# A change to a kernel

A Trainium2 kernel in raw Bass. Each change is traced through the code before it is run; then its result is given, and at the end why.

## The inputs

The reference program's inputs, by name, type and shape:

~~~text
x: float32 [2, 1024, 256]
ctx_1024: float32 [2, 77, 256]
mask_BxSxS2_bk1: bool [2, 1024, 77]
L0_attn_W_qkv: float32 [256, 3072]
L0_attn_W_o1: float32 [1024, 256]
L0_attn_W_o2: float32 [256, 256]
L0_attn_gamma: float32 [256]
L0_xattn_Wq: float32 [256, 256]
L0_xattn_bq: float32 [256]
L0_xattn_Wk: float32 [256, 256]
L0_xattn_bk: float32 [256]
L0_xattn_Wv: float32 [256, 256]
L0_xattn_bv: float32 [256]
L0_xattn_Wo: float32 [256, 256]
L0_xattn_bo: float32 [256]
L0_ffn_expert_sel: float32 [64, 256]
L0_ffn_keys: float32 [64, 256, 128]
L0_ffn_values: float32 [64, 128, 256]
~~~

## The kernel

This version passes the check below. Parts that the changes do not touch are left out, as marked.

~~~python
from contextlib import ExitStack
import numpy as np
import concourse.bass as bass
from concourse import mybir
F32 = mybir.dt.float32
F32R = mybir.dt.float32r
BF16 = mybir.dt.bfloat16
U32 = mybir.dt.uint32
I32 = mybir.dt.int32
U8 = mybir.dt.uint8
ALU = mybir.AluOpType
ACT = mybir.ActivationFunctionType
AX = mybir.AxisListType.X
P = 128
BATCH, SEQ, DIM = 2, 1024, 256
HEADS, DH = 16, 64
PAIRS = HEADS // 2
KT = DIM // P
TT = SEQ // P
HALF = 512
EPS = 1e-5
SK = 77
NEG = -3.0e38
DX = DIM // HEADS
CHUNK = 4
# ... lines 26 to 29 left out
def last_unit(half, m):
    return 2 * (CHUNK * (half + 1) - 1) + m
TILES_IN = BATCH * TT
# ... lines 33 to 41 stand in the diff
STEPS = UNITS + LAG
PROJ_AT = {1: 0, 3: 1, 5: 2, 7: 3, 11: 4, 15: 5}
XT_AT = {4: 0, 5: 1, 6: 2, 7: 3}
FIRST_PROJ_AT = {8: 0, 10: 1, 12: 2, 14: 3, 16: 4, 17: 5}
# ... lines 46 to 52 left out
def transpose_chunks():
    out, seen = [], {"dve": 0, "act": 0}
# ... lines 55 to 65 left out
def build_program(nc, t):
    ctx = ExitStack()
    with ctx:
        def sem(name):
            return ctx.enter_context(nc.semaphore(name))
        def sb_in(c, name, shape, dt=F32):
            return c.enter_context(nc.sbuf_tensor(name, shape, dt))
        ps = [ctx.enter_context(nc.psum_tensor(f"bank{i}", [P, HALF], F32)) for i in range(4, 8)]
        sc = ctx.enter_context(nc.psum_tensor("scores", [P, 4, HALF], F32))
        tb, ob, pj = ps[0:2], ps[2], ps[3]
        def proj_bank(j, first):
            return pj[:] if first or j in (0, 3) else sc[:, 2 * j - 1, :]
        ident = sb_in(ctx, "ident", [P, P])
# ... lines 79 to 81 left out
        mv = sb_in(ctx, "mv", [P, TT, 2])
        veps = sb_in(ctx, "veps", [P, TT])
        std = sb_in(ctx, "std", [P, TT])
        rstd = sb_in(ctx, "rstd", [P, TT])
# ... lines 86 to 113 left out
        ctx2 = ExitStack()
# ... lines 115 to 136 left out
        s_x1 = sem("s_x1"); s_st = sem("s_st")
        x1c = sb_in(ctx2, "x1c", [P, TT, DIM])
        maskc = sb_in(ctx2, "maskc", [P, TT, SK], U8)
        wx = sb_in(ctx2, "wx", [P, 4, KT, DIM])
        sel_w = sb_in(ctx2, "sel_w", [P, KT, EXPERTS])
        bqk = sb_in(ctx2, "bqk", [P, 2, KT])
# ... lines 143 to 167 stand in the diff
        qT = sb_in(m2, "qT", [P, KT, SEQ])
        sx = sb_in(m2, "sx", [P, SXBUFS, HEADS // 2, SK])
        mx = sb_in(m2, "mx", [P, 2, HEADS // 2])
        ptx = sb_in(m2, "ptx", [P, HEADS, HALF])
        kT = sb_in(m2, "kT", [P, KT, SK])
        kblk = sb_in(m2, "kblk", [P, KT, HEADS // 2, SK])
        itotal = sb_in(m2, "itotal", [P, 2, HALF])
        el = sb_in(m2, "el", [P, TT, EXPERTS])
        sel = sb_in(m2, "sel", [P, TT, EXPERTS])
# ... lines 177 to 219 stand in the diff
        s_kv = sem("s_kv"); s_kvd = sem("s_kvd")
        s_var2 = sem("s_var2"); s_std2 = sem("s_std2"); s_ln = sem("s_ln")
        s_tr2 = sem("s_tr2"); s_trv = sem("s_trv"); s_tra = sem("s_tra")
        s_q2 = sem("s_q2"); s_qd = sem("s_qd")
        s_sx = sem("s_sx"); s_mxx = sem("s_mxx"); s_sub = sem("s_sub"); s_ex = sem("s_ex")
        s_px = sem("s_px"); s_pxv = sem("s_pxv"); s_pxa = sem("s_pxa")
# ... lines 226 to 243 stand in the diff
        def pairs(eng, b, body):
            again = b < BATCH - 1
            with eng.Fori(0, PAIRS // 2 - 1) as it:
# ... lines 247 to 253 left out
        def evac_chunks(eng, name, PB, what, copy):
            for idx, (m, c, tiles, who, _) in enumerate(CHUNKS):
# ... lines 256 to 259 left out
                if m == "sums":
                    copy(inv_b[:], tb[idx % 2][:]).then_inc(s_ev[name], 1)
# ... lines 262 to 268 left out
        def taken(eng, name, b, u):
# ... lines 270 to 274 left out
            at = P * (i % CHUNK)
            dst = ptx[0:SK, 8 * m + 4 * j:8 * m + 4 * j + 4, at:at + P]
            src = tb[j][0:SK, :].rearrange("s (h q) -> s h q", h=4)
# ... lines 278 to 282 left out
        def _(sp):
# ... lines 284 to 288 left out
            def stack(PT, u):
                for which in range(2):
                    sp.wait_ge(s_lo, PT * 4 + 2 * (which + 1))
                    for hh in range(2):
                        for part in range(2):
                            rows = slice(64 * part + 32 * hh, 64 * part + 32 * hh + 32)
                            for buf, hl in ((qk_hi, 0), (qk_lo, 1)):
                                src = buf[rows, which, :].bitcast(F32)
                                if which == 0:
                                    at = 64 * hl + 32 * part
                                    sp.dma_start(stk[at:at + 32, u, hh, 0, :].bitcast(F32), src).then_inc(s_stk[u], 16)
                                else:
                                    for dup in range(2):
                                        at = 64 * dup + 32 * part
                                        sp.dma_start(stk[at:at + 32, u, hh, 1 + hl, :].bitcast(F32), src).then_inc(s_stk[u], 16)
# ... lines 304 to 318 left out
            for b in range(BATCH):
                def body(PB, pair, pair2, u, use, nxt, nxt2, first):
                    if nxt2:
                        sp.wait_ge(s_pj, (PB + 1) * 6)
                        load_w(pair2, u)
                    if nxt and first:
                        sp.wait_ge(s_rot, PB * 4 + 4)
# ... lines 326 to 338 stand in the diff
                sp.wait_ge(s_st, (b + 1) * 16)
# ... lines 340 to 372 stand in the diff
            def scale_wq(PT, u, use):
                pool.wait_ge(s_w[u], (use + 1) * 16)
                apart(pool)
                pool.tensor_scalar(wbuf[:, u, :, 0:P], wbuf[:, u, :, 0:P], DH ** -0.5, None, ALU.mult).then_inc(s_wq, 1)
            def rotate(PT):
                for j in range(4):
# ... lines 379 to 381 left out
                    pool.tensor_tensor(rot[:, j % 2], t1[:, j % 2], t2[:, j % 2], ALU.add).then_inc(s_rot, 1)
                    pool.wait_ge(s_rot, PT * 4 + j + 1)
                    pool.wait_ge(s_hi, PT * 4 + j + 1)
                    dst = slice(HALF * (j % 2), HALF * (j % 2 + 1))
                    pool.tensor_tensor(qk_lo[:, j // 2, dst], rot[:, j % 2], qk_hi[:, j // 2, dst].bitcast(F32),
                                       ALU.subtract).then_inc(s_lo, 1)
# ... lines 388 to 390 left out
            for b in range(BATCH):
                def body(PB, pair, pair2, u, use, nxt, nxt2, first):
                    if nxt:
                        rotate(PB + 1)
# ... lines 395 to 435 stand in the diff
                if j == 0:
                    pe.wait_ge(s_wq, PT + 1)
                    if first:
                        pe.wait_ge(s_xta, PT // PAIRS * 2 + 2)
                        pe.wait_ge(s_xtv, PT // PAIRS * 2 + 2)
# ... lines 441 to 452 left out
                else:
                    for i in range(4):
                        tt = 4 * (j - 4) + i
# ... lines 456 to 522 left out
            for b in range(BATCH):
                def body(PB, pair, pair2, u, use, nxt, nxt2, first):
                    at = FIRST_PROJ_AT if first else PROJ_AT
# ... lines 526 to 554 left out
                if b < BATCH - 1:
                    pe.wait_ge(s_v, (b + 1) * (2 * PAIRS) + 2)
                pe.wait_ge(s_ot, (b + 1) * (2 * PAIRS))
# ... lines 558 to 572 left out
                outputs(0)
                hidden_T(1, 1)
# ... lines 575 to 592 stand in the diff
                    for k in range(KT):
                        pe.matmul(tb[0][:, SK * m:SK * (m + 1)], wx[:, 1, k, P * m:P * (m + 1)], ctxT[:, k, :], start=k == 0, stop=k == KT - 1)
# ... lines 595 to 601 stand in the diff
                    for m in range(KT):
                        for k in range(KT):
# ... lines 604 to 649 left out
                for u in range(UX + LAG):
# ... lines 651 to 654 left out
                    if u in HEADS_OUT_AT:
                        head_out(*HEADS_OUT_AT[u], ob, pj)
                pe.wait_ge(s_sub, b * UX + UX)
# ... lines 658 to 691 stand in the diff
            def tile_keys(n, s):
                pe.wait_ge(s_xg, n + 1)
# ... lines 694 to 697 left out
            def tile_values(n, s):
                pe.wait_ge(s_h, n + 1)
                pe.matmul(sc[:, 2 + s % 2, 0:DIM], hT[:, s % 2, :], vsel[:, s % 2, :],
                          start=True, stop=True).then_inc(s_f2, 1)
# ... lines 702 to 718 left out
        def _(act):
            def exps(PB, n):
# ... lines 721 to 726 left out
                src = sc[:, 2 * (n % 2):2 * (n % 2) + 2, :].rearrange("p a b -> p (a b)")[:, 0:w]
# ... lines 728 to 750 left out
            for b in range(BATCH):
                def body(PB, pair, pair2, u, use, nxt, nxt2, first):
                    at = FIRST_PROJ_AT if first else PROJ_AT
# ... lines 754 to 769 left out
                def relu(c, m):
                    act.wait_ge(s_h1, b * 4 + 2 * c + m + 1)
                    act.activation(h1T[:, m, HALF * c:HALF * (c + 1)], sc[:, 2 * c + m, :], ACT.Relu).then_inc(s_h1a, 1)
# ... lines 773 to 778 left out
            def ln_and_transposes(b, k):
                act.wait_ge(s_var2, b * 2 + k)
                act.activation(std[:], veps[:], ACT.Sqrt).then_inc(s_std2, 1)
# ... lines 782 to 788 stand in the diff
                        act.wait_ge(s_sub, b * UX + u + 1)
# ... lines 790 to 794 left out
                act.activation(el[:], ob[:].rearrange("p (t e) -> p t e", t=TT), ACT.Exp, scale=-1.0).then_inc(s_el, 1)
            act.wait_ge(s_map, 1)
            act.wait_ge(s_keys, 16 * BATCH)
            def keys_of(n, s):
# ... lines 799 to 805 stand in the diff
                for i in range(8):
                    tile_in(it * 8 + i, i)
                    keys_of(it * 8 + (i + 1), i + 1)
            for n in range(MOE_TILES - 8, MOE_TILES):
# ... lines 810 to 815 stand in the diff
            def link(ins):
# ... lines 817 to 820 left out
            def ln_stats(src, tiles=range(TT)):
# ... lines 822 to 827 left out
                dve.tensor_scalar(veps[:], mv[:, :, 1], EPS, None, ALU.add).then_inc(s_var, 1)
# ... lines 829 to 838 left out
            def rope(PT, j, first):
# ... lines 840 to 842 left out
                cols = slice(HALF * (j % 2), HALF * (j % 2 + 1))
# ... lines 844 to 847 left out
            def row_max(PB, n):
# ... lines 849 to 851 left out
                src = sc[:, 2 * (n % 2):2 * (n % 2) + 2, :].rearrange("p a b -> p (a b)")[:, 0:w]
# ... lines 853 to 858 left out
            def out_T(PB, pair, g):
# ... lines 860 to 862 left out
                dst = oT[:, bass.ds(pair, 1), HALF * g:HALF * (g + 1)].rearrange("p o s -> p (o s)")
# ... lines 864 to 874 left out
            for b in range(BATCH):
                def body(PB, pair, pair2, u, use, nxt, nxt2, first):
                    at = FIRST_PROJ_AT if first else PROJ_AT
# ... lines 878 to 908 left out
                for h in range(2):
# ... lines 910 to 922 left out
                    last = dve.tensor_tensor(xb[:, half, :], xb[:, half, :], on[:, half], ALU.add)
                last.then_inc(s_x1, 1)
            steps = [0]
# ... lines 926 to 934 stand in the diff
                for i in range(TT):
                    last = dve.bn_aggr(mv[:, i, :], stats[:, i, :])
                then(last, b)
# ... lines 938 to 947 stand in the diff
                    dve.wait_ge(s_tr2, b * 8 + 4 * (k - 1) + 2 * h + 1)
# ... lines 949 to 965 stand in the diff
                dve.wait_ge(s_kv, b + 1)
# ... lines 967 to 977 left out
                for n in range(4):
                    h, m = n // 2, n % 2
                    dve.wait_ge(s_q2, b * 4 + n + 1)
                    dve.tensor_scalar(qT[:, m, HALF * h:HALF * (h + 1)], q_bank[n][:], bqk[:, 0, m:m + 1], DX ** -0.5,
                                      ALU.add, ALU.mult).then_inc(s_qd, 1)
                def score_max(u):
                    m = u % 2
                    dve.wait_ge(s_sx, b * UX + u + 1)
                    dve.tensor_reduce(mx[:, m, :].rearrange("p (j h) -> p j h", j=2),
                                      sc[:, 2 * m:2 * m + 2, 0:4 * SK].rearrange("p j (h k) -> p j h k", h=4),
                                      axis=AX, op=ALU.max).then_inc(s_mxx, 1)
                def score_shift(u):
# ... lines 990 to 993 left out
                    dve.tensor_tensor(sx[:, u % SXBUFS].rearrange("p (j h) k -> p j h k", j=2),
                                      sc[:, 2 * m:2 * m + 2, 0:4 * SK].rearrange("p j (h k) -> p j h k", h=4),
                                      mx[:, m, :].rearrange("p (j h) -> p j h", j=2).unsqueeze(3).to_broadcast([P, 2, 4, SK]),
                                      ALU.subtract).then_inc(s_sub, 1)
                def normalised(n, out, total):
# ... lines 999 to 1002 left out
                    dve.tensor_tensor(oTc[:, m, HALF * h:HALF * (h + 1)], out[:], itotal[:, n % 2], ALU.mult).then_inc(s_ovd, 1)
# ... lines 1004 to 1012 left out
                for i in range(4):
# ... lines 1014 to 1025 stand in the diff
                then(dve.reciprocal(sel[:], el[:]), b)
                for i in range(TT):
                    last = dve.max(top[:, i, :], sel[:, i, :])
                then(last, b)
# ... lines 1030 to 1054 stand in the diff
                ins.then_inc(s_md, 1)
# ... lines 1056 to 1085 stand in the diff
                e = dve.value_load(etile[0:1, bass.ds(n, 1)], min_val=0, max_val=EXPERTS - 1)
# ... lines 1087 to 1117 stand in the diff
    cos, sin = np.cos(ang).T.astype(np.float32), np.sin(ang).T.astype(np.float32)
# ... lines 1119 to 1136 stand in the diff
def layout(inputs):
    a = {k: np.asarray(v) for k, v in inputs.items()}
# ... lines 1139 to 1157 left out
def make(nc, arrays):
    t = {}
# ... lines 1160 to 1168 stand in the diff
    import concourse.bacc as bacc
    from concourse.bass_utils import run_bass_kernel_spmd
# ... lines 1171 to 1173 left out
    result = run_bass_kernel_spmd(nc, [{"in_" + k: v for k, v in arrays.items()}], core_ids=[0])
    return result.results[0]["out"].reshape(BATCH, SEQ, DIM)
~~~

## The check

Each version is built for the chip and then run in the instruction-level simulator with its race detector on. The run must end, and the outputs must be finite and agree with the reference within bounds. A version can fail by a data race, a semaphore race, a deadlock, NaN or inf, wrong values, a read of memory that it has not written, or a refusal by the build. The simulator fills memory that was never written with NaN and refuses most reads of bytes that still belong to an earlier tile. The race detector takes semaphore waits and drains, with what follows from them, as order. Queue order serves between TensorE's matmuls and transposes, except in the row-tile case below; on another engine it does not order a compute instruction's write after an earlier compute instruction's read, whatever the distance. It also counts as data races, when nothing orders them, two engines on one PSUM bank and 32-partition quadrant, reads included; two matmuls from different row tiles of one tiling mode into one bank and quadrant; and two Pool instructions in which different Q7 cores both read or both write the same 16 partitions, the cores being counted from each operand's start partition. A wait on an engine's compute instruction covers its earlier compute instructions. Most reads of SBUF or PSUM bytes last written under another tensor's name are refused, padding included.

## Change 1, to the kernel above

~~~diff
--- before.py
+++ after.py
@@ -33,9 +33,12 @@
 EXPERTS, TOPK = 64, 4
 NOTES = TT * TOPK
 HID = 128
-PLACES = BATCH * SEQ
 MOE_TILES = BATCH * SEQ * TOPK // P + EXPERTS
 RING = 8
+GROUP = 4
+ROW = DIM + 8
+ENTRIES = TILES_IN * TOPK
+ASSIGNED = BATCH * SEQ * TOPK
 UNITS = 2 * TT
 PROBS = 3
 LAG = 2
@@ -143,25 +146,24 @@
         bvo = sb_in(ctx2, "bvo", [P, 2, DIM])
         ctxT = sb_in(ctx2, "ctxT", [P, KT, SK])
         headm = sb_in(ctx2, "headm", [P, HEADS // 2])
-        x3 = sb_in(ctx2, "x3", [P, TT, DIM])
+        x3 = sb_in(ctx2, "x3", [P, TT, ROW])
         vz = sb_in(ctx2, "vz", [SK, HEADS, 2 * DX])
         onez = sb_in(ctx2, "onez", [SK, 2, 2 * DX])
         macc = sb_in(ctx2, "macc", [P, EXPERTS], BF16)
         tri_b = sb_in(ctx2, "tri_b", [P, P], BF16)
         ones_b = sb_in(ctx2, "ones_b", [P, P], BF16)
         iota_e = sb_in(ctx2, "iota_e", [P, EXPERTS])
-        tokid = sb_in(ctx2, "tokid", [P, TILES_IN])
+        tok4 = sb_in(ctx2, "tok4", [P, TILES_IN])
+        place_c = sb_in(ctx2, "place_c", [EXPERTS, 4, EXPERTS], BF16)
         x2 = sb_in(ctx2, "x2", [P, TILES_IN, DIM])
         keys = sb_in(ctx2, "keys", [P, EXPERTS, KT * HID])
         chose = sb_in(ctx2, "chose", [P, TILES_IN * TOPK, EXPERTS], BF16)
         expert = sb_in(ctx2, "expert", [P, TILES_IN * TOPK])
-        rank = sb_in(ctx2, "rank", [P, TILES_IN * TOPK])
         gate = sb_in(ctx2, "gate", [P, TILES_IN * TOPK])
-        rowidx = sb_in(ctx2, "rowidx", [P, MOE_TILES], U32)
-        etile = sb_in(ctx2, "etile", [P, MOE_TILES], I32)
-        yslot = sb_in(ctx2, "yslot", [P, TILES_IN * TOPK], U32)
-        slots = sb_in(ctx2, "slots", [P, NOTES], U32)
-        tokens = sb_in(ctx2, "tokens", [P, TT])
+        slots = sb_in(ctx2, "slots", [P, ENTRIES], U32)
+        tiles_b = sb_in(ctx2, "tiles_b", [EXPERTS, BATCH, P], BF16)
+        tiles_i = sb_in(ctx2, "tiles_i", [EXPERTS, 2, P], I32)
+        edge = sb_in(ctx2, "edge", [P, 2, EXPERTS])
         m2 = ExitStack()
         mbias = sb_in(m2, "mbias", [P, TT, SK], BF16)
         xTc = sb_in(m2, "xTc", [P, KT, SEQ])
@@ -177,43 +179,34 @@
         top = sb_in(m2, "top", [P, TT, 8])
         topi = sb_in(m2, "topi", [P, TT, 8], U32)
         mch = sb_in(m2, "mch", [P, TT, EXPERTS], BF16)
-        msum = sb_in(m2, "msum", [P, EXPERTS])
-        slotf = sb_in(m2, "slotf", [P, NOTES])
-        zeros = sb_in(m2, "zeros", [P, EXPERTS * PLACES // P])
+        place = sb_in(m2, "place", [P, TT, EXPERTS])
         m2.close()
         q_bank = [ob, pj, tb[0], tb[1]]
         oTc = xTc
+        xln = ptx[:, 4:8, :].rearrange("p a b -> p (a b)").rearrange("p (t d) -> p t d", t=TT)
         prod = ptx[:, 0:NOTES * EXPERTS // HALF, :].rearrange("p a b -> p (a b)").rearrange("p (n e) -> p n e", n=NOTES)
         m3 = ExitStack()
         vals = sb_in(m3, "vals", [P, EXPERTS, DIM])
-        prod3 = x1c[:, :, :].rearrange("p t d -> p (t d)").rearrange("p (n e) -> p n e", n=NOTES)
+        yin = vals[:, :, :].rearrange("p e d -> p (e d)").rearrange("p (t j d) -> p t j d", t=TILES_IN, j=TOPK)
         iota_t = sb_in(m3, "iota_t", [EXPERTS, MOE_TILES])
-        iota_pt = sb_in(m3, "iota_pt", [P, MOE_TILES])
         iota_ee = sb_in(m3, "iota_ee", [EXPERTS, P])
-        cnt = sb_in(m3, "cnt", [EXPERTS, P])
-        cnti = sb_in(m3, "cnti", [EXPERTS, 2, P], I32)
-        tiles_f = sb_in(m3, "tiles_f", [EXPERTS, P])
-        tiles_b = sb_in(m3, "tiles_b", [EXPERTS, P], BF16)
-        first = sb_in(m3, "first", [EXPERTS, P])
-        first_b = sb_in(m3, "first_b", [P, EXPERTS])
-        after = sb_in(m3, "after", [EXPERTS, 1])
-        begun = sb_in(m3, "begun", [EXPERTS, 2, MOE_TILES])
+        iota_j = sb_in(m3, "iota_j", [P, GROUP, TOPK])
+        begin_end = sb_in(m3, "begin_end", [EXPERTS, 4])
         owner = sb_in(m3, "owner", [EXPERTS, MOE_TILES])
-        blockf = sb_in(m3, "blockf", [EXPERTS, P])
-        block_i = sb_in(m3, "block_i", [MOE_TILES, 1], U32)
-        table_t = sb_in(m3, "table_t", [MOE_TILES, P])
-        ybase = sb_in(m3, "ybase", [P, TILES_IN * TOPK])
-        idxb = sb_in(m3, "idxb", [P, 2, RING], U32)
+        etile = sb_in(m3, "etile", [P, MOE_TILES], I32)
+        etile_f = sb_in(m3, "etile_f", [P, MOE_TILES])
+        mine = sb_in(m3, "mine", [P, GROUP, TOPK])
+        which = sb_in(m3, "which", [P, GROUP])
+        dest = sb_in(m3, "dest", [P, 2 * RING], U32)
         xin = x3
         xgT = sb_in(m3, "xgT", [P, 2, KT * P])
         ksel = sb_in(m3, "ksel", [P, 4, KT * HID])
         vsel = sb_in(m3, "vsel", [P, 2, DIM])
         hT = sb_in(m3, "hT", [P, 2, P])
-        ysb = sb_in(m3, "ysb", [P, 4, DIM])
+        ysb = x1c
         m3.close()
         ctx2.close()
         s_c2 = sem("s_c2")
-        s_zr = sem("s_zr"); s_zero = sem("s_zero")
         s_keys = sem("s_keys"); s_vals = sem("s_vals")
         s_x1c = sem("s_x1c"); s_mask = sem("s_mask"); s_ctx = sem("s_ctx")
         s_cd = sem("s_cd")
@@ -226,18 +219,20 @@
         s_ov = sem("s_ov"); s_tot = sem("s_tot"); s_ovd = sem("s_ovd")
         s_bo = sem("s_bo"); s_wox = sem("s_wox"); s_x2 = sem("s_x2")
         s_lg = sem("s_lg"); s_el = sem("s_el")
+        s_fill = sem("s_fill")
+        s_cnt = sem("s_cnt"); s_tiles = sem("s_tiles"); s_edge = sem("s_edge")
         s_mch = sem("s_mch"); s_rk = sem("s_rk"); s_slot = sem("s_slot")
-        s_x3d = sem("s_x3d"); s_scat = sem("s_scat")
-        s_c3 = sem("s_c3")
+        s_scat = sem("s_scat")
+        s_c3 = sem("s_c3"); s_own = sem("s_own")
         s_md = sem("s_md")
         s_m = sem("s_m"); s_mv = sem("s_mv"); s_map = sem("s_map")
-        s_blk = sem("s_blk"); s_tab = sem("s_tab")
-        s_idx = sem("s_idx"); s_g = [sem(f"s_g{i}") for i in range(RING)]
+        s_ld = [sem(f"s_ld{i}") for i in range(RING)]
         s_t3 = sem("s_t3"); s_xg = sem("s_xg")
+        s_dst = sem("s_dst"); s_dj = sem("s_dj")
         s_f1 = sem("s_f1"); s_h = sem("s_h"); s_f2 = sem("s_f2"); s_y = sem("s_y")
-        s_ys = [sem(f"s_ys{i}") for i in range(4)]
-        s_cg = [sem(f"s_cg{i}") for i in range(RING)]
-        s_comb = sem("s_comb"); s_out = sem("s_out")
+        s_ys = [sem(f"s_ys{i}") for i in range(RING)]
+        s_yin = [sem(f"s_yin{i}") for i in range(TILES_IN)]
+        s_acc = sem("s_acc"); s_comb = sem("s_comb"); s_out = sem("s_out")
         block = ctx.enter_context(nc.Block())
         def apart(eng):
             eng.sem_inc(s_apart, 1)
@@ -326,13 +321,15 @@
                         load([(xn, x_of(b + 1))], s_x)
                     if nxt:
                         stack(PB + 1, 1 - u)
+                    sp.dma_start(t["xs"][bass.ts(PB, MOE_TILES // (BATCH * PAIRS) * P), :].rearrange("(n p) c -> p n c", p=P),
+                                 t["blank"]).then_inc(s_fill, 16)
                 pairs(sp, b, body)
                 if b == BATCH - 1:
                     sp.wait_ge(s_exp, BATCH * PAIRS * UNITS)
                     apart(sp)
                     load([(wx[:], t["wx"]), (sel_w[:], t["sel_w"]), (bqk[:], t["bqk"]), (bvo[:], t["bvo"]),
                           (headm[:], t["headm"]), (tri_b[:], t["tri_b"]), (ones_b[:], t["ones_b"]), (iota_e[:], t["iota_e"]),
-                          (tokid[:], t["tokid"])], s_c2)
+                          (tok4[:], t["tok4"]), (place_c[:], t["place_c"])], s_c2)
                     load_sequence(0)
                 sp.wait_ge(s_x1, b + 1)
                 sp.dma_start(t["x1"][b].rearrange("(t p) d -> p t d", p=P), xb[:]).then_inc(s_st, 16)
@@ -340,33 +337,30 @@
                 apart(sp)
                 if b < BATCH - 1:
                     load([(xb[:], x_of(b + 1))], s_xr)
-            sp.wait_ge(s_zr, 1)
-            sp.dma_start(t["table"].rearrange("(p n) o -> p (n o)", p=P), zeros[:]).then_inc(s_zero, 16)
             for b in range(BATCH):
                 load([(keys[:, EXPERTS // BATCH * b:EXPERTS // BATCH * (b + 1), :],
                        t["keys"][:, EXPERTS // BATCH * b:EXPERTS // BATCH * (b + 1), :])], s_keys)
                 if b >= 1:
                     sp.wait_ge(s_x2, b)
                     load_sequence(b)
-                sp.wait_ge(s_ln, b * 2 + 2)
-                sp.dma_start(t["x3"][b].rearrange("(t p) d -> p t d", p=P), x3[:]).then_inc(s_x3d, 16)
-                sp.wait_ge(s_x3d, b * 16 + 16)
-                apart(sp)
             sp.wait_ge(s_slot, BATCH + 1)
-            sp.wait_ge(s_x3d, 16 * BATCH)
-            for dst, src in ((iota_t[:], t["iota_t"]), (iota_pt[:], t["iota_pt"]), (iota_ee[:], t["iota_ee"])):
+            for dst, src in ((iota_t[:], t["iota_t"]), (iota_ee[:], t["iota_ee"]), (iota_j[:], t["iota_j"])):
                 sp.dma_start(dst, src).then_inc(s_c3, 16)
             sp.dma_start(vals[:], t["vals"]).then_inc(s_vals, 16)
-            with sp.Fori(0, MOE_TILES // 4) as it:
-                for i in range(4):
-                    sp.wait_ge(s_y, it * 4 + (i + 1))
-                    sp.dma_start(t["yg"][bass.ts(it * 4 + i, P), :], ysb[:, i, :]).then_inc(s_ys[i], 16)
-            with sp.Fori(0, TILES_IN) as tt:
-                sp.wait_ge(s_comb, tt * TOPK + (TOPK + RING))
-                sp.dma_start(t["out"][bass.ts(tt, P), :], x2[:, bass.ds(tt, 1), :].rearrange("p o d -> p (o d)")).then_inc(s_out, 16)
+            sp.wait_ge(s_scat, 16 * ENTRIES)
+            def load_tile(n):
+                sp.dma_start(xin[:, n % RING, :], t["xs"][P * n:P * (n + 1), :]).then_inc(s_ld[n % RING], 16)
+            for n in range(MOE_TILES):
+                if n >= RING:
+                    sp.wait_ge(s_t3, n - RING + 1)
+                    sp.wait_ge(s_dst, (n - RING) // GROUP + 1)
+                load_tile(n)
+            sp.wait_ge(s_f2, MOE_TILES)
+            for s in range(RING):
+                sp.wait_ge(s_ys[s], 16 * (MOE_TILES // RING))
+            for i in range(TILES_IN):
+                sp.dma_start(yin[:, i], t["yg"][ASSIGNED // TILES_IN * i:ASSIGNED // TILES_IN * (i + 1), :].rearrange("(p j) d -> p j d", j=TOPK)).then_inc(s_yin[i], 16)
             sp.wait_ge(s_out, 16 * TILES_IN)
-            for i in range(4):
-                sp.wait_ge(s_ys[i], 16 * (MOE_TILES // 4))
             sp.wait_ge(s_st, 16 * BATCH)
         @block.gpsimd
         def _(pool):
@@ -395,41 +389,25 @@
                     if nxt2:
                         scale_wq(PB + 2, u, use + 1)
                 pairs(pool, b, body)
-            pool.wait_ge(s_st, 16 * BATCH)
-            pool.memset(zeros[:], 0.0).then_inc(s_zr, 1)
-            with pool.Fori(0, BATCH) as b:
+            for b in range(BATCH):
                 pool.wait_ge(s_ln, b * 2 + 1)
+                pool.wait_ge(s_c2, 16 * 10)
                 apart(pool)
                 pool.tensor_tensor(x1c[:], x1c[:], bvo[:, 1, :].unsqueeze(1).to_broadcast([P, TT, DIM]), ALU.add).then_inc(s_bo, 1)
-                pool.wait_ge(s_zero, 16)
+                pool.wait_ge(s_fill, 16 * BATCH * PAIRS)
                 pool.wait_ge(s_slot, b + 2)
-                apart(pool)
                 for i in range(NOTES):
-                    pool.indirect_dma_start(t["table"], bass.IndirectOffsetOnAxis(ap=slots[:, i:i + 1], axis=0),
-                                            tokens[:, i // TOPK:i // TOPK + 1], None).then_inc(s_scat, 16)
-                pool.wait_ge(s_scat, b * (16 * NOTES) + 16 * NOTES)
-            pool.wait_ge(s_scat, 16 * TILES_IN * TOPK)
-            pool.wait_ge(s_x3d, 16 * BATCH)
-            pool.wait_ge(s_blk, 1)
-            pool.indirect_dma_start(table_t[:], None, t["table"].rearrange("(n p) o -> n (p o)", p=P),
-                                    bass.IndirectOffsetOnAxis(ap=block_i[:], axis=0)).then_inc(s_tab, 16)
-            pool.wait_ge(s_map, 1)
-            def gather_ring(n, u, indices, src, free, arrived):
-                pool.tensor_copy(idxb[:, u], indices[:, bass.ts(n, RING)]).then_inc(s_idx, 1)
-                pool.wait_ge(s_idx, n + 1 + (MOE_TILES // RING if src is t["yg"] else 0))
-                for i in range(RING):
-                    if i % 4 == 0:
-                        pool.wait_ge(free, n * RING + i + 4)
-                        apart(pool)
-                    pool.indirect_dma_start(xin[:, i, :], None, src, bass.IndirectOffsetOnAxis(ap=idxb[:, u, i:i + 1], axis=0)).then_inc(arrived[i], 16)
-            with pool.Fori(0, MOE_TILES // (2 * RING)) as it:
-                for u in range(2):
-                    gather_ring(it * 2 + u, u, rowidx, t["x3"].rearrange("c n d -> (c n) d"), s_t3, s_g)
-            for i in range(4):
-                pool.wait_ge(s_ys[i], 16 * (MOE_TILES // 4))
-            with pool.Fori(0, TILES_IN * TOPK // (2 * RING)) as it:
-                for u in range(2):
-                    gather_ring(it * 2 + u, u, yslot, t["yg"], s_comb, s_cg)
+                    c = b * NOTES + i
+                    pool.indirect_dma_start(t["xs"], bass.IndirectOffsetOnAxis(ap=slots[:, c:c + 1], axis=0),
+                                            x3[:, i // TOPK, :], None).then_inc(s_scat, 16)
+            def scatter_rows(n, s):
+                if s % GROUP == 0:
+                    pool.wait_ge(s_dst, n // GROUP + 1)
+                pool.wait_ge(s_y, n + 1)
+                pool.indirect_dma_start(t["yg"], bass.IndirectOffsetOnAxis(ap=dest[:, s:s + 1], axis=0), ysb[:, s % RING, :], None,
+                                        bounds_check=ASSIGNED - 1, oob_is_err=False).then_inc(s_ys[s % RING], 16)
+            for n in range(MOE_TILES):
+                scatter_rows(n, n % (2 * RING))
         @block.tensor
         def _(pe):
             def proj(PT, u, j, first):
@@ -575,18 +553,18 @@
                 outputs(1)
                 if b < BATCH - 1:
                     pe.wait_ge(s_x1, b + 1)
-            pe.wait_ge(s_c2, 16 * 9)
-            def transpose_sequence(b, k):
+            pe.wait_ge(s_c2, 16 * 10)
+            def transpose_sequence(b, k, src):
                 pe.wait_ge(s_ln, b * 2 + k)
                 for h in range(2):
                     for kt in range(KT):
                         for i in range(CHUNK):
                             last = pe.transpose(sc[:, 2 * h + kt, P * i:P * (i + 1)],
-                                                x3[:, CHUNK * h + i, P * kt:P * (kt + 1)], ident[:])
+                                                src[:, CHUNK * h + i, P * kt:P * (kt + 1)], ident[:])
                         last.then_inc(s_tr2, 1)
                 pe.wait_ge(s_trv, b * 4 + 2 * k)
                 pe.wait_ge(s_tra, b * 4 + 2 * k)
-            with pe.Fori(0, BATCH) as b:
+            for b in range(BATCH):
                 pe.wait_ge(s_slot, b + 1)
                 pe.wait_ge(s_ctx, b * 16 + 16)
                 for m in range(KT):
@@ -595,7 +573,7 @@
                 for k in range(KT):
                     last = pe.matmul(tb[1][0:SK, 0:DIM], ctxT[:, k, :], wx[:, 2, k, :], start=k == 0, stop=k == KT - 1)
                 last.then_inc(s_kv, 1)
-                transpose_sequence(b, 1)
+                transpose_sequence(b, 1, xln)
                 for h in range(2):
                     if h == 1:
                         pe.wait_ge(s_kvd, b + 1)
@@ -658,34 +636,47 @@
                 project(0)
                 head_out(1, 1, tb[0], tb[1])
                 project(1)
-                transpose_sequence(b, 2)
+                transpose_sequence(b, 2, x3)
                 for i in range(TT):
                     for k in range(KT):
                         last = pe.matmul(ob[:, EXPERTS * i:EXPERTS * (i + 1)], xTc[:, k, P * i:P * (i + 1)], sel_w[:, k, :],
                                          start=k == 0, stop=k == KT - 1)
                 last.then_inc(s_lg, 1)
                 pe.wait_ge(s_mch, b + 1)
-                for i in range(TT):
+                seen = [mch[:, i, :] for i in range(TT)] + ([macc[:]] if b else [])
+                for i, m in enumerate(seen):
+                    last = pe.matmul(tb[0][0:EXPERTS, 0:P], m, ones_b[:], start=i == 0, stop=i == len(seen) - 1)
+                last.then_inc(s_cnt, 1)
+                def ranks(i):
                     out = pj[:, EXPERTS * i:EXPERTS * (i + 1)]
                     pe.matmul(out, tri_b[:], mch[:, i, :], start=True, stop=False)
                     for j in range(i):
                         pe.matmul(out, ones_b[:], mch[:, j, :], start=False, stop=False)
-                    last = pe.matmul(out, ones_b[:], macc[:], start=False, stop=True)
-                last.then_inc(s_rk, 1)
-            pe.wait_ge(s_slot, BATCH + 1)
-            pe.matmul(tb[0][0:EXPERTS, 0:P], macc[:], ones_b[:], start=True, stop=True).then_inc(s_m, 1)
-            pe.wait_ge(s_mv, 1)
-            pe.matmul(tb[1][0:EXPERTS, 0:P], tri_b[0:EXPERTS, 0:EXPERTS], tiles_b[:], start=True, stop=True)
-            pe.matmul(ob[:, 0:EXPERTS], tiles_b[:], tri_b[0:EXPERTS, 0:EXPERTS], start=True, stop=True).then_inc(s_m, 1)
-            pe.wait_ge(s_mv, 2)
-            pe.matmul(sc[:, 0, 0:P], owner[:], blockf[:], start=True, stop=True)
+                    if b:
+                        pe.matmul(out, ones_b[:], macc[:], start=False, stop=False)
+                for i in range(TT):
+                    ranks(i)
+                pe.wait_ge(s_tiles, b + 1)
+                if b:
+                    edges = tb[1]
+                    pe.matmul(edges[:, 0:EXPERTS], tiles_b[:, 0, :], place_c[:, 1, :], start=True, stop=True)
+                    pe.matmul(edges[:, EXPERTS:2 * EXPERTS], tiles_b[:, 0, :], place_c[:, 2, :], start=True, stop=False)
+                    pe.matmul(edges[:, EXPERTS:2 * EXPERTS], tiles_b[:, 1, :], place_c[:, 0, :], start=False, stop=True).then_inc(s_edge, 1)
+                pe.matmul(pj[:].rearrange("p (t e) -> p t e", t=TT), tiles_b[:, 0, :],
+                          place_c[:, 0, :].unsqueeze(1).to_broadcast([EXPERTS, TT, EXPERTS]), start=False, stop=True).then_inc(s_rk, 1)
+            ends = ob[0:EXPERTS, 0:4]
+            strict, incl, ones = tri_b[0:EXPERTS, 0:EXPERTS], place_c[:, 3, :], ones_b[0:EXPERTS, 0:EXPERTS]
+            pe.matmul(ends[:, 0:1], strict, tiles_b[:, 0, 0:1], start=True, stop=True)
+            pe.matmul(ends[:, 1:2], incl, tiles_b[:, 0, 0:1], start=True, stop=True)
+            for c, upto in ((2, strict), (3, incl)):
+                pe.matmul(ends[:, c:c + 1], ones, tiles_b[:, 0, 0:1], start=True, stop=False)
+                last = pe.matmul(ends[:, c:c + 1], upto, tiles_b[:, 1, 0:1], start=False, stop=True)
+            last.then_inc(s_m, 1)
+            pe.wait_ge(s_own, 1)
             pe.matmul(sc[:, 1, 0:MOE_TILES], iota_ee[:], owner[:], start=True, stop=True).then_inc(s_m, 1)
-            pe.wait_ge(s_tab, 16)
-            pe.transpose(sc[:, 2, 0:MOE_TILES], table_t[:], ident[:]).then_inc(s_m, 1)
-            pe.sem_inc(s_t3, RING)
             pe.wait_ge(s_map, 1)
             def tile_T(n, s, use):
-                pe.wait_ge(s_g[s % RING], use * 16 + 16)
+                pe.wait_ge(s_ld[s % RING], use * 16 + 16)
                 for k in range(KT):
                     last = pe.transpose(tb[s % 2][:, P * k:P * (k + 1)], xin[:, s % RING, P * k:P * (k + 1)], ident[:])
                 last.then_inc(s_t3, 1)
@@ -782,7 +773,7 @@
                 for h in range(2):
                     act.wait_ge(s_tr2, b * 8 + 4 * (k - 1) + 2 * h + 2)
                     act.activation(xTc[:, 1, HALF * h:HALF * (h + 1)], sc[:, 2 * h + 1, :], ACT.Copy).then_inc(s_tra, 1)
-            with act.Fori(0, BATCH) as b:
+            for b in range(BATCH):
                 ln_and_transposes(b, 1)
                 for u in range(UX + LAG):
                     if u < UX:
@@ -799,7 +790,7 @@
                 e = act.value_load(etile[0:1, bass.ds(n, 1)], min_val=0, max_val=EXPERTS - 1)
                 act.activation(ksel[:, s % 4, :], keys[:, bass.ds(e, 1), :].rearrange("p o d -> p (o d)"), ACT.Copy)
             def tile_in(n, s):
-                act.wait_ge(s_t3, n + RING + 1)
+                act.wait_ge(s_t3, n + 1)
                 act.activation(xgT[:, s % 2, :], tb[s % 2][:, 0:KT * P], ACT.Copy).then_inc(s_xg, 1)
             keys_of(0, 0)
             with act.Fori(0, MOE_TILES // 8 - 1) as it:
@@ -810,6 +801,9 @@
                 tile_in(n, n)
                 if n + 1 < MOE_TILES:
                     keys_of(n + 1, n + 1)
+            for i in range(TILES_IN):
+                act.wait_ge(s_comb, i + 1)
+                act.dma_start(t["out"][P * i:P * (i + 1), :], x2[:, i, :]).then_inc(s_out, 16)
         @block.vector
         def _(dve):
             chain = [0]
@@ -926,9 +920,9 @@
             def then(ins, b):
                 steps[0] += 1
                 ins.then_inc(s_cd, 1)
-                dve.wait_ge(s_cd, b * CHAIN_PER_SEQUENCE + steps[0])
+                dve.wait_ge(s_cd, steps[0])
                 apart(dve)
-            def layer_norm(b, k, src):
+            def layer_norm(b, k, src, dst):
                 for i in range(TT):
                     last = dve.bn_stats(stats[:, i, :], src(i))
                 then(last, b)
@@ -938,10 +932,12 @@
                 dve.tensor_scalar(veps[:], mv[:, :, 1], EPS, None, ALU.add).then_inc(s_var2, 1)
                 dve.wait_ge(s_std2, b * 2 + k)
                 then(dve.reciprocal(rstd[:], std[:]), b)
-                dve.wait_ge(s_st, 16 * BATCH)
-                apart(dve)
+                if k == 1 and b == 0:
+                    dve.wait_ge(s_st, 16 * BATCH)
+                if k == 2 and b >= 1:
+                    dve.wait_ge(s_scat, b * (16 * NOTES))
                 for i in range(TT):
-                    last = dve.tensor_scalar(x3[:, i, :], src(i), mv[:, i, 0:1], rstd[:, i:i + 1], ALU.subtract, ALU.mult)
+                    last = dve.tensor_scalar(dst(i), src(i), mv[:, i, 0:1], rstd[:, i:i + 1], ALU.subtract, ALU.mult)
                 last.then_inc(s_ln, 1)
             def transposes_out(b, k):
                 for h in range(2):
@@ -949,17 +945,17 @@
                     dve.tensor_copy(xTc[:, 0, HALF * h:HALF * (h + 1)], sc[:, 2 * h, :]).then_inc(s_trv, 1)
             dve.wait_ge(s_x1, BATCH)
             apart(dve)
-            dve.wait_ge(s_c2, 16 * 9)
+            dve.wait_ge(s_c2, 16 * 10)
             dve.memset(vz[:], 0.0)
             for odd in range(2):
                 dve.memset(onez[:, odd, DX * odd:DX * (odd + 1)], 1.0)
                 dve.memset(onez[:, odd, DX * (1 - odd):DX * (2 - odd)], 0.0)
+            dve.memset(x3[:, :, DIM + 1 + TOPK:ROW], 0.0)
             dve.memset(macc[:], 0.0).then_inc(s_slot, 1)
-            with dve.Fori(0, BATCH) as b:
-                steps[0] = 0
+            for b in range(BATCH):
                 dve.wait_ge(s_x1c, b * 16 + 16)
                 apart(dve)
-                layer_norm(b, 1, lambda i: x1c[:, i, :])
+                layer_norm(b, 1, lambda i: x1c[:, i, :], lambda i: xln[:, i, :])
                 dve.wait_ge(s_mask, b * 16 + 16)
                 dve.tensor_scalar(mbias[:], maskc[:], NEG, None, ALU.mult)
                 transposes_out(b, 1)
@@ -1014,12 +1010,12 @@
                     if i == 2:
                         normalised(3, tb[0], tb[1])
                     dve.wait_ge(s_wox, b * 2 + i // 2 + 1)
-                    last = dve.tensor_tensor(x2[:, bass.ds(b * TT + 2 * i, 2), :], sc[:, i, :].rearrange("p (t d) -> p t d", t=2),
+                    last = dve.tensor_tensor(x2[:, b * TT + 2 * i:b * TT + 2 * i + 2, :], sc[:, i, :].rearrange("p (t d) -> p t d", t=2),
                                              x1c[:, 2 * i:2 * i + 2, :], ALU.add)
                 last.then_inc(s_x2, 1)
                 dve.wait_ge(s_x2, b + 1)
                 apart(dve)
-                layer_norm(b, 2, lambda i: x2[:, bass.ds(b * TT + i, 1), :].rearrange("p o d -> p (o d)"))
+                layer_norm(b, 2, lambda i: x2[:, b * TT + i, :], lambda i: x3[:, i, 0:DIM])
                 transposes_out(b, 2)
                 dve.wait_ge(s_el, b + 1)
                 then(dve.tensor_scalar(el[:], el[:], 1.0, None, ALU.add), b)
@@ -1030,25 +1026,42 @@
                 for i in range(TT):
                     last = dve.max_index(topi[:, i, :], top[:, i, :], sel[:, i, :])
                 then(last, b)
-                cols = bass.ts(b, NOTES)
+                cols = slice(NOTES * b, NOTES * (b + 1))
                 dve.tensor_copy(gate[:, cols].rearrange("p (t j) -> p t j", t=TT), top[:, :, 0:TOPK])
                 then(dve.tensor_copy(expert[:, cols].rearrange("p (t j) -> p t j", t=TT), topi[:, :, 0:TOPK]), b)
                 then(dve.tensor_tensor(chose[:, cols, :], iota_e[:, :].unsqueeze(1).to_broadcast([P, NOTES, EXPERTS]),
                                        expert[:, cols].unsqueeze(2).to_broadcast([P, NOTES, EXPERTS]), ALU.is_equal), b)
                 with nc.allow_low_precision(reason="sums of zeros and ones, exact in bfloat16"):
                     dve.tensor_reduce(mch[:], chose[:, cols, :].rearrange("p (t j) e -> p t e j", t=TT), axis=AX, op=ALU.add).then_inc(s_mch, 1)
-                dve.wait_ge(s_rk, b + 1)
+                if b == 0:
+                    with nc.allow_low_precision(reason="counts of at most eight, exact in bfloat16"):
+                        dve.tensor_reduce(macc[:], mch[:].rearrange("p t e -> p e t"), axis=AX, op=ALU.add)
+                dve.tensor_copy(x3[:, :, DIM:DIM + 1].rearrange("p t o -> p (t o)"), tok4[:, TT * b:TT * (b + 1)])
+                dve.tensor_copy(x3[:, :, DIM + 1:DIM + 1 + TOPK], expert[:, cols].rearrange("p (t j) -> p t j", t=TT))
+                dve.wait_ge(s_cnt, b + 1)
+                then(dve.tensor_scalar(tiles_i[:, 0], tb[0][0:EXPERTS, 0:P], float(P - 1), None, ALU.add), b)
+                then(dve.tensor_scalar(tiles_i[:, 1], tiles_i[:, 0], P.bit_length() - 1, None, ALU.arith_shift_right), b)
+                if b == 0:
+                    dve.tensor_copy(tiles_b[:, 0], tiles_i[:, 1]).then_inc(s_tiles, 1)
+                    dve.wait_ge(s_rk, b + 1)
+                    at = lambda i: pj[:, EXPERTS * i:EXPERTS * (i + 1)]
+                else:
+                    dve.tensor_tensor(tiles_b[:, 1], tiles_i[:, 1], tiles_b[:, 0], ALU.subtract).then_inc(s_tiles, 1)
+                    dve.wait_ge(s_edge, 1)
+                    then(dve.tensor_copy(edge[:], tb[1][:, 0:2 * EXPERTS].rearrange("p (c e) -> p c e", c=2)), b)
+                    dve.wait_ge(s_rk, b + 1)
+                    ranks = pj[:].rearrange("p (t e) -> p t e", t=TT)
+                    wide = lambda c: edge[:, c, :].unsqueeze(1).to_broadcast([P, TT, EXPERTS])
+                    then(dve.tensor_tensor(place[:], ranks, wide(0), ALU.is_ge), b)
+                    then(dve.tensor_tensor(place[:], place[:], wide(1), ALU.mult), b)
+                    then(dve.tensor_tensor(place[:], ranks, place[:], ALU.add), b)
+                    at = lambda i: place[:, i, :]
                 for i in range(TT):
-                    last = dve.tensor_tensor(prod[:, TOPK * i:TOPK * (i + 1), :], chose[:, bass.ds(b * NOTES + TOPK * i, TOPK), :],
-                                             pj[:, EXPERTS * i:EXPERTS * (i + 1)].unsqueeze(1).to_broadcast([P, TOPK, EXPERTS]), ALU.mult)
+                    last = dve.tensor_tensor(prod[:, TOPK * i:TOPK * (i + 1), :], chose[:, b * NOTES + TOPK * i:b * NOTES + TOPK * (i + 1), :],
+                                             at(i).unsqueeze(1).to_broadcast([P, TOPK, EXPERTS]), ALU.mult)
                 then(last, b)
-                dve.tensor_reduce(msum[:], mch[:].rearrange("p t e -> p e t"), axis=AX, op=ALU.add)
-                then(dve.tensor_reduce(rank[:, cols], prod[:], axis=AX, op=ALU.add), b)
-                dve.tensor_tensor(macc[:], macc[:], msum[:], ALU.add)
-                then(dve.scalar_tensor_tensor(slotf[:], expert[:, cols], float(PLACES), rank[:, cols], ALU.mult, ALU.add), b)
-                dve.tensor_copy(tokens[:], tokid[:, bass.ts(b, TT)])
-                dve.tensor_copy(slots[:], slotf[:]).then_inc(s_slot, 1)
-            assert steps[0] == CHAIN_PER_SEQUENCE, steps
+                with nc.allow_low_precision(reason="one whole number below 2**24 and zeros, exact"):
+                    dve.tensor_reduce(slots[:, cols], prod[:], axis=AX, op=ALU.add).then_inc(s_slot, 1)
             made = [0]
             def do(ins):
                 made[0] += 1
@@ -1056,30 +1069,14 @@
                 dve.wait_ge(s_md, made[0])
             dve.wait_ge(s_c3, 16 * 3)
             dve.wait_ge(s_m, 1)
-            do(dve.tensor_copy(cnt[:], tb[0][0:EXPERTS, 0:P]))
-            do(dve.tensor_scalar(cnti[:, 0], cnt[:], float(P - 1), None, ALU.add))
-            do(dve.tensor_scalar(cnti[:, 1], cnti[:, 0], P.bit_length() - 1, None, ALU.arith_shift_right))
-            dve.tensor_copy(tiles_f[:], cnti[:, 1])
-            dve.tensor_copy(tiles_b[:], cnti[:, 1]).then_inc(s_mv, 1)
+            do(dve.tensor_copy(begin_end[:], ob[0:EXPERTS, 0:4]))
+            do(dve.tensor_scalar(owner[:], iota_t[:], begin_end[:, 1:2], None, ALU.is_ge))
+            do(dve.scalar_tensor_tensor(owner[:], iota_t[:], begin_end[:, 0:1], owner[:], ALU.is_ge, ALU.subtract))
+            do(dve.scalar_tensor_tensor(owner[:], iota_t[:], begin_end[:, 3:4], owner[:], ALU.is_ge, ALU.subtract))
+            dve.scalar_tensor_tensor(owner[:], iota_t[:], begin_end[:, 2:3], owner[:], ALU.is_ge, ALU.subtract).then_inc(s_own, 1)
             dve.wait_ge(s_m, 2)
-            dve.tensor_copy(first_b[:], ob[:, 0:EXPERTS])
-            do(dve.tensor_copy(first[:], tb[1][0:EXPERTS, 0:P]))
-            do(dve.tensor_tensor(after[:], first[:, 0:1], tiles_f[:, 0:1], ALU.add))
-            dve.tensor_scalar(begun[:, 0], iota_t[:], first[:, 0:1], None, ALU.is_ge)
-            do(dve.tensor_scalar(begun[:, 1], iota_t[:], after[:, 0:1], None, ALU.is_ge))
-            do(dve.scalar_tensor_tensor(blockf[:], iota_ee[:], float(PLACES // P), first[:], ALU.mult, ALU.subtract))
-            dve.tensor_tensor(owner[:], begun[:, 0], begun[:, 1], ALU.subtract).then_inc(s_mv, 1)
-            dve.wait_ge(s_m, 3)
-            dve.tensor_tensor(block_i[:], sc[:, 0, 0:1], iota_pt[:, 0:1], ALU.add).then_inc(s_blk, 1)
-            dve.tensor_copy(etile[:], sc[:, 1, 0:MOE_TILES])
-            for q in range(BATCH):
-                cols = slice(NOTES * q, NOTES * (q + 1))
-                do(dve.tensor_tensor(prod3, chose[:, cols, :], first_b[:, :].unsqueeze(1).to_broadcast([P, NOTES, EXPERTS]), ALU.mult))
-                do(dve.tensor_reduce(ybase[:, cols], prod3, axis=AX, op=ALU.add))
-            do(dve.scalar_tensor_tensor(ybase[:], ybase[:], float(P), rank[:], ALU.mult, ALU.add))
-            do(dve.tensor_copy(yslot[:], ybase[:]))
-            dve.wait_ge(s_m, 4)
-            do(dve.tensor_copy(rowidx[:], sc[:, 2, 0:MOE_TILES]))
+            dve.tensor_copy(etile_f[:], sc[:, 1, 0:MOE_TILES])
+            do(dve.tensor_copy(etile[:], sc[:, 1, 0:MOE_TILES]))
             dve.sem_inc(s_map, 1)
             dve.wait_ge(s_vals, 16)
             def hidden(n, s):
@@ -1087,31 +1084,42 @@
                 dve.tensor_copy(vsel[:, s % 2, :], vals[:, bass.ds(e, 1), :].rearrange("p o d -> p (o d)"))
                 dve.wait_ge(s_f1, n + 1)
                 dve.tensor_scalar(hT[:, s % 2, :], sc[:, s % 2, 0:P], 0.0, None, ALU.max).then_inc(s_h, 1)
+            def destinations(g):
+                r = GROUP * g % RING
+                c = GROUP * g % (2 * RING)
+                for s in range(r, r + GROUP):
+                    dve.wait_ge(s_ld[s], 16 * (GROUP * g // RING + 1))
+                dve.tensor_tensor(mine[:], xin[:, r:r + GROUP, DIM + 1:DIM + 1 + TOPK],
+                                  etile_f[:, GROUP * g:GROUP * (g + 1)].unsqueeze(2).to_broadcast([P, GROUP, TOPK]), ALU.is_equal).then_inc(s_dj, 1)
+                dve.wait_ge(s_dj, 3 * g + 1)
+                dve.tensor_tensor(mine[:], mine[:], iota_j[:], ALU.mult).then_inc(s_dj, 1)
+                dve.wait_ge(s_dj, 3 * g + 2)
+                dve.tensor_reduce(which[:], mine[:], axis=AX, op=ALU.add).then_inc(s_dj, 1)
+                dve.wait_ge(s_dj, 3 * g + 3)
+                dve.tensor_tensor(dest[:, c:c + GROUP], which[:], xin[:, r:r + GROUP, DIM:DIM + 1].rearrange("p s o -> p (s o)"),
+                                  ALU.add).then_inc(s_dst, 1)
             def result(n, s):
                 dve.wait_ge(s_f2, n + 1)
-                if not isinstance(n, int) or n >= 4:
-                    dve.wait_ge(s_ys[s % 4], (n - s % 4) * 4)
-                dve.tensor_copy(ysb[:, s % 4, :], sc[:, 2 + s % 2, 0:DIM]).then_inc(s_y, 1)
-            for n in range(5):
-                hidden(n, n)
+                if n >= RING:
+                    dve.wait_ge(s_ys[s % RING], 16 * (n // RING))
+                dve.tensor_copy(ysb[:, s % RING, :], sc[:, 2 + s % 2, 0:DIM]).then_inc(s_y, 1)
+            for n in range(MOE_TILES + 1):
+                if n < MOE_TILES:
+                    if n % GROUP == 0:
+                        destinations(n // GROUP)
+                    hidden(n, n)
                 if n >= 1:
                     result(n - 1, n - 1)
-            with dve.Fori(0, (MOE_TILES - 8) // 8) as it:
-                for i in range(8):
-                    hidden(it * 8 + 5 + i, 5 + i)
-                    result(it * 8 + 4 + i, 4 + i)
-            for n in range(MOE_TILES - 3, MOE_TILES + 1):
-                if n < MOE_TILES:
-                    hidden(n, n)
-                result(n - 1, n - 1)
-            dve.sem_inc(s_comb, RING)
-            with dve.Fori(0, TILES_IN * TOPK // RING) as it:
-                for i in range(RING):
-                    dve.wait_ge(s_cg[i], it * 16 + 16)
-                    row = x2[:, bass.ds(it * (RING // TOPK) + i // TOPK, 1), :].rearrange("p o d -> p (o d)")
-                    dve.scalar_tensor_tensor(row, xin[:, i, :], gate[:, bass.ds(it * RING + i, 1)], row, ALU.mult, ALU.add).then_inc(s_comb, 1)
-                    dve.wait_ge(s_comb, it * RING + (i + 1 + RING))
-CHAIN_PER_SEQUENCE = 16
+            for i in range(TILES_IN):
+                dve.wait_ge(s_yin[i], 16)
+                for j in range(TOPK):
+                    c = TOPK * i + j
+                    step = dve.scalar_tensor_tensor(x2[:, i, :], yin[:, i, j, :], gate[:, c:c + 1], x2[:, i, :], ALU.mult, ALU.add)
+                    if j < TOPK - 1:
+                        step.then_inc(s_acc, 1)
+                        dve.wait_ge(s_acc, (TOPK - 1) * i + j + 1)
+                    else:
+                        step.then_inc(s_comb, 1)
 def constants():
     inv = (1.0 / 10000.0 ** (np.arange(0, DH, 2, dtype=np.float32) / DH)).astype(np.float32)
     ang = np.arange(SEQ, dtype=np.float32)[:, None] * inv[None, :]
@@ -1119,18 +1127,23 @@
     bf = np.dtype("bfloat16")
     eye = np.eye(P, dtype=np.float32)
     i = np.arange(P)
+    n = np.arange(EXPERTS)
+    strict, here = (n[:, None] < n[None, :]).astype(np.float32), np.eye(EXPERTS, dtype=np.float32)
     return {
         "cos": np.ascontiguousarray(np.tile(cos, (4, 1))),
         "sin": np.ascontiguousarray(np.concatenate([sin, sin, -sin, -sin])),
         "ident": eye,
         "tri_b": (i[:, None] < i[None, :]).astype(bf),
         "ones_b": np.ones((P, P), bf),
-        "tokid": (P * np.arange(TILES_IN)[None, :] + i[:, None]).astype(np.float32),
+        "tok4": (TOPK * (P * np.arange(TILES_IN)[None, :] + i[:, None])).astype(np.float32),
+        "blank": np.tile(np.r_[np.zeros(DIM), ASSIGNED, -np.ones(TOPK), np.zeros(ROW - DIM - 1 - TOPK)].astype(np.float32),
+                         (P, MOE_TILES // (BATCH * PAIRS), 1)),
+        "place_c": np.stack([P * strict, P * (strict + here), P * (1 - strict - here), strict + here], axis=1).astype(bf),
+        "iota_j": np.tile(np.arange(TOPK, dtype=np.float32), (P, GROUP, 1)),
         "headm": (i[:, None] // DX == np.arange(HEADS // 2)[None, :]).astype(np.float32),
         "iota_e": np.tile(np.arange(EXPERTS, dtype=np.float32), (P, 1)),
         "iota_t": np.tile(np.arange(MOE_TILES, dtype=np.float32), (EXPERTS, 1)),
         "iota_ee": np.tile(np.arange(EXPERTS, dtype=np.float32)[:, None], (1, P)),
-        "iota_pt": (P * np.arange(MOE_TILES)[None, :] + i[:, None]).astype(np.float32),
         "ident_b": eye.astype(bf),
         "causal_b": np.where(i[None, :] > i[:, None], np.float32(NEG), np.float32(0)).astype(bf),
     }
@@ -1160,9 +1173,8 @@
     for name, arr in arrays.items():
         t[name] = nc.dram_tensor("in_" + name, arr.shape, mybir.dt.from_np(arr.dtype), kind="ExternalInput").ap()
     t["x1"] = nc.dram_tensor("x1", (BATCH, SEQ, DIM), F32, kind="Internal").ap()
-    t["x3"] = nc.dram_tensor("x3_rows", (BATCH, SEQ, DIM), F32, kind="Internal").ap()
-    t["table"] = nc.dram_tensor("table", (EXPERTS * PLACES, 1), F32, kind="Internal").ap()
-    t["yg"] = nc.dram_tensor("yg", (MOE_TILES * P, DIM), F32, kind="Internal").ap()
+    t["xs"] = nc.dram_tensor("xs", (MOE_TILES * P, ROW), F32, kind="Internal").ap()
+    t["yg"] = nc.dram_tensor("yg", (ASSIGNED, DIM), F32, kind="Internal").ap()
     t["out"] = nc.dram_tensor("out", (BATCH * SEQ, DIM), F32, kind="ExternalOutput").ap()
     build_program(nc, t)
 def kernel(**inputs):
~~~

### Trace

1. Hunks in order.
- Constants: PLACES goes; GROUP=4, ROW=264, ENTRIES=64 and ASSIGNED=8192 arrive. MOE_TILES stays 64+64=128.
- SBUF: x3 is widened to 264 columns. place_c, tok4, tiles_i, edge, place, xln, yin, begin_end, mine, which and dest are new. ysb aliases x1c.
- Semaphores: s_fill, s_cnt, s_tiles, s_edge, s_own, s_ld, s_dst, s_dj, s_yin and s_acc.
- SP: fills DRAM xs, loads tiles from it, then loads yin.
- Pool: scatters x3 rows into xs, and later ysb rows into yg.
- PE: count, rank, edge and place matmuls in tb[0], pj, tb[1] and ob.
- ACT: issues the output DMAs.
- DVE: writes slots, tile owners, destinations and the combine.
- Constants and DRAM: blank, place_c, iota_j; xs is (16384, 264), yg is (8192, 256).

2. Space. The printed ctx2 additions are x3 256, place_c 512, slots 128, tiles_b 512, tiles_i 1024 and edge 512, less 1568 removed: +1376 bytes. m3 loses ysb (4096), cnt, cnti, first, begun, table_t and others, several KiB more than it gains. m2 loses zeros (4096) and gains place (2048). The total therefore shrinks where m3 is the peak.

3. Fill. `t["xs"][bass.ts(PB, MOE_TILES // (BATCH * PAIRS) * P), :]` takes 8*128=1024 rows, and blank is (128, 8, 264). PB 0 covers rows 0..1023, PB 15 covers 15360..16383. Sixteen DMAs give s_fill 256, and Pool waits `16 * BATCH * PAIRS`=256 before scattering. The full count means that the data has landed.

4. c2 loads: wx, sel_w, bqk, bvo, headm, tri_b, ones_b, iota_e, tok4, place_c are ten, matching `16 * 10` in PE, Pool and DVE.

5. x3 memset. Does `dve.memset(x3[:, :, DIM + 1 + TOPK:ROW], 0.0)` precede the store of xb? It runs after s_x1 reaches 2, but before DVE waits s_st 32. Formerly x3 was first written after that wait. Whether xb lies under x3 is decided in left-out lines. Neighbours headm and vz are written before s_st too, but x3 lies between them. This stays a possibility only.

6. xln and prod. xln is ptx[:,4:8], 2048 elements = 8*256; prod is ptx[:,0:4]. They are disjoint. For b=0, s_st is waited before xln is written. x3 at b=1, k=2 waits s_scat 512, so the first sequence's scatters have finished reading it.

7. Keys load without s_zr: SP has already waited s_x1 2 and s_st 32, which follow the last attention work on DVE and the store. The x1c reload for b=1 waits s_x2 1, after the last read of x1c.

8. Count matmuls, b=0: PE waits s_mch 1, then accumulates eight mch tiles into tb[0][0:64, 0:128] with start only at i=0. DVE waits s_cnt 1, adds 127 and shifts by 7, giving tiles per expert. tiles_b[:,0] is written with s_tiles 1. That group is sound.

9. Rank matmuls. Is the sum in pj intact when the last matmul adds to it? `ranks(i)` issues `pe.matmul(out, tri_b[:], mch[:, i, :], start=True, stop=False)` on pj columns 64i..64i+63. All eight column groups are one 2 KiB bank, on all four quadrants.
- i=0: start clears the bank's bits, then sets those of columns 0..63.
- i=1: start clears the whole bank, columns 0..63 included, then sets 64..127. `ones_b` with mch[0], start=False, adds there.
- i=3: only columns 192..255 end with bits set.
- i=7: only columns 448..511 end with bits set. Data in 0..447 is kept, but its bits are clear.
Within each group the sum is right, because no other start comes between its matmuls.

10. The closing matmul is `pe.matmul(pj[:].rearrange(...), tiles_b[:, 0, :], place_c[:, 0, :].unsqueeze(1).to_broadcast(...), start=False, stop=True)` over all 512 columns. The Trainium skill's PSUM page states that a start matmul clears the bits of the whole bank in its quadrants, and that a matmul without it overwrites where the bit is clear. So columns 448..511 get rank + 128*first(e), while columns 0..447 are overwritten with 128*first(e) alone. On a chip nothing raises an error at this point. No start=True remains only at i=0: the printed line gives it for every i. The same holds for b=1.

11. Consequence in slots. For b=0, `at = lambda i: pj[...]` multiplies chose by pj. Every assignment of tiles 0..6 to expert e gets slot 128*first(e): 3584 assignments share at most 64 rows. Only tile 7's 512 have distinct ranks within an expert. For b=1, ranks in tiles 0..6 are again 128*first(e), below edge 0 for any expert with a tile in sequence 0, so these fall on the same rows too. Slots stay within 16384, so there is no out-of-bounds access.

12. Consequence in xs. Scatters write repeated rows; by the skill's DMA page a repeated index in one DMA keeps one writer's row. Separate scatters are issued without a wait between them, so equal rows across DMAs are also unordered writes to DRAM. Whether the detector resolves indirect addresses row by row is not shown; the 32 table scatters of one sequence were likewise unordered, but hit distinct rows.

13. Consequence in yg. A surviving xs row has 4 times its token number in column 256 and experts in 257..260, so `dest` = 4*token + j names one of 8192 rows. Blank rows have 8192 and are dropped by `bounds_check=ASSIGNED - 1`. At most 64 + 1024 rows or so of yg are written. yg is Internal DRAM with no fill, and `sp.dma_start(yin[:, i], t["yg"][...])` reads all 8192. The rest is NaN from the simulator's fill. So the values are not merely off.

14. Edges and ends. tb[1] columns 0..63 start and stop; columns 64..127 start, then accumulate with their own bits still set. In ob, each of columns 2 and 3 is completed before the next start. These are sound. ob's earlier reader, ACT, is covered by s_el and then s_tiles.

15. Tile ring. Load n=8 waits s_t3 1 and s_dst 1; load n=127 waits s_t3 120 and s_dst 30. destinations(0) waits four s_ld at 16; destinations(31) has r=4 and waits 16*16. SP does not depend on a later group for those slots. result(8) waits s_ys[0] 16, and scatter 0 needs s_y 1 and s_dst 1. dest slots for g=4 reuse those of g=0: that write, at n=16, follows result(14), which waited s_ys[6]; result 8..11 waited s_ys[0..3], so scatters 0..3 are done. No cycle appears.

16. yin overwrites vals after s_f2 128, whose matmuls follow s_h and so the vsel copies. Same tensor name. The combine chain waits s_acc 3i+j+1, and output i waits s_comb i+1.

17. Weighing. The cleared bits in pj are certain on every schedule. Their likely effect is lost rows in xs, hence unwritten rows of yg read as NaN. Possible alternatives are a race report for the colliding scatters, which would be met earlier, a refusal of the unwritten yg read, or the x3 memset against xb. The forecast is a failure, met most likely as NaN.

Verdict before the run: it produces NaN or inf (chance of passing: 6 in 100).

### Result

The version failed with a data race.

~~~text
RaceCondition: Single-core race (core 0)
READ(mch) without proper synchronization with prior op WRITE(mch) which is DVE instruction #1012, but this READ is only synchronized with DVE instructions through #1011.
Prior Instruction I-9128 : DVE TensorReduce out=[dt.bfloat16@mch_set:[[512, 128], [1, 512]]] in=[dt.bfloat16@chose_set:[[4096, 128], [256, 8], [1, 64], [64, 4]]] op=AluOpType.add axis=AxisListType.X  update:S[s_mch]++1
Current Instruction I-9129 : DVE TensorReduce out=[dt.bfloat16@macc_set:[[64, 128], [1, 64]]] in=[dt.bfloat16@mch_set:[[512, 128], [1, 64], [64, 8]]] op=AluOpType.add axis=AxisListType.X 
~~~

## Trying a fix

The message names DVE #1012, the `mch` reduction that raises `s_mch`, as the unordered write. The reader is the next instruction, the `macc` reduction added under `if b == 0`; DVE is synchronized only through #1011. On DVE, issue order does not cover this read, and only PE waits for `s_mch`. The repair needs a DVE wait for `s_mch` at b + 1, placed in that branch because `macc` is the only immediate reader. The other printed DVE chains carry waits. Behind this lies the separate fault of trace steps 9 and 10: eight starts in bank `pj` leave bits only on columns 448 to 511 before the closing matmul. Adding the tile base inside each `ranks(i)`, after `s_tiles`, closes each sum before the next start.

~~~diff
--- before.py
+++ after.py
@@ -655,6 +655,5 @@
                     if b:
                         pe.matmul(out, ones_b[:], macc[:], start=False, stop=False)
-                for i in range(TT):
-                    ranks(i)
+                    return pe.matmul(out, tiles_b[:, 0, :], place_c[:, 0, :], start=False, stop=True)
                 pe.wait_ge(s_tiles, b + 1)
                 if b:
@@ -663,6 +662,7 @@
                     pe.matmul(edges[:, EXPERTS:2 * EXPERTS], tiles_b[:, 0, :], place_c[:, 2, :], start=True, stop=False)
                     pe.matmul(edges[:, EXPERTS:2 * EXPERTS], tiles_b[:, 1, :], place_c[:, 0, :], start=False, stop=True).then_inc(s_edge, 1)
-                pe.matmul(pj[:].rearrange("p (t e) -> p t e", t=TT), tiles_b[:, 0, :],
-                          place_c[:, 0, :].unsqueeze(1).to_broadcast([EXPERTS, TT, EXPERTS]), start=False, stop=True).then_inc(s_rk, 1)
+                for i in range(TT):
+                    last = ranks(i)
+                last.then_inc(s_rk, 1)
             ends = ob[0:EXPERTS, 0:4]
             strict, incl, ones = tri_b[0:EXPERTS, 0:EXPERTS], place_c[:, 3, :], ones_b[0:EXPERTS, 0:EXPERTS]
@@ -1035,4 +1035,5 @@
                     dve.tensor_reduce(mch[:], chose[:, cols, :].rearrange("p (t j) e -> p t e j", t=TT), axis=AX, op=ALU.add).then_inc(s_mch, 1)
                 if b == 0:
+                    dve.wait_ge(s_mch, b + 1)
                     with nc.allow_low_precision(reason="counts of at most eight, exact in bfloat16"):
                         dve.tensor_reduce(macc[:], mch[:].rearrange("p t e -> p e t"), axis=AX, op=ALU.add)
~~~

The wait covers the `mch` write, and PE raises nothing on which it depends. Each rank group now ends before the next start clears the bank, so its sum stays as data. `s_tiles` depends only on `s_cnt`, so moving the ranks behind it makes no cycle, and `s_rk` still rises once per sequence. No space changes. The remaining risk is in code not yet reached: unordered indirect scatters into `xs` and `yg`, and the second sequence. A pass is more likely than not. Chance of passing: 72 in 100.

The patched version passed the check.

The run confirms that the patched version passes, though it was not run on a chip. The patch cures the race, but the wait and the `pj` repair were not run apart, so no run shows that the `pj` repair is needed; that rests on the PSUM rule. It gives up starting the rank matmuls before the `s_tiles` wait. The wait and the `macc` reduction could also both stand after the two `x3` copies; the wait alone could not, because it has to come before the reduction. "`s_tiles` depends only on `s_cnt`" is false: the DVE waits `s_mch` first when `b == 0`.

## Why change 1 failed

The deciding rule is in the check and on the Trainium skill's Vector engine page: issue order and the DRAIN do not make a same-engine read after write safe. Before the change, the reduction of `mch` into `msum` followed `dve.wait_ge(s_rk, b + 1)`. PE raises `s_rk` only after its own wait on `s_mch`, so the write was covered.

On a chip the hazard class is real, since the page measured stale reads. Whether this pair reads stale bytes is not run: the measured tail was about 32 bf16 columns, and this reader reaches columns 480 to 511 only from its 264th element on.

The trace in hindsight. No step visited the added `macc` reduction. Step 8 followed `s_mch` to PE only and went on to `tiles_b`. Its "That group is sound" holds for the count matmuls, but it did not look at the DVE's own next read of `mch`. The printed lines show the increment and the dependent read next to each other with no wait, while most neighbouring dependent pairs use `then`. That was enough before the run.

Steps 9 and 10 name a second fault that stands by the PSUM page. The patched version does not have it. No run reached it in the failing form, so its consequences in steps 11 to 13, NaN included, are not run.

Step 17 ranked NaN first and named as possible races only the scatters and the `x3` memset, neither of which is the reported pair.

To carry over. When a change adds or moves a DVE read of a buffer that the DVE has just written, look for a DVE wait or a drain between the two that covers the writer; an increment that only PE waits on orders nothing for the DVE's next instruction.
